# A change to a kernel

A Trainium2 kernel in raw Bass. Each change is traced through the code before it is run; then its result is given, and at the end why.

## The inputs

From the reference program:

~~~python
kernel_name = 'mk_lm_tower_d1_tok_ids256_r4_ae6283'
~~~

The reference program's inputs, by name, type and shape:

~~~text
x: int32 [2, 2048]
L0_tok_shared_embedding: float32 [12504, 64]
L0_tok_hash_weights_table: float32 [25000, 2]
L0_attn_Q: float32 [8, 64, 64]
L0_attn_E: float32 [8, 64, 64]
L0_ffn_ln1_w: float32 [64]
L0_ffn_ln2_w: float32 [64]
L0_ffn_wq: float32 [64, 64]
L0_ffn_wk: float32 [32, 64]
L0_ffn_wv: float32 [32, 64]
L0_ffn_wo: float32 [64, 64]
L0_ffn_router_w: float32 [8, 64]
L0_ffn_w1: float32 [8, 170, 64]
L0_ffn_w2: float32 [8, 64, 170]
L0_ffn_w3: float32 [8, 170, 64]
~~~

## The kernel

This version passes the check below. Parts that the changes do not touch are left out, as marked.

~~~python
from contextlib import ExitStack
import concourse.bass as bass
from concourse import mybir
F32 = mybir.dt.float32
BF16 = mybir.dt.bfloat16
I32 = mybir.dt.int32
U32 = mybir.dt.uint32
ALU = mybir.AluOpType
ACT = mybir.ActivationFunctionType
AX = mybir.AxisListType.X
P = 128
C = 64
NB, T = 2, 2048
BLK = 512
TPB = BLK // P
NBLK = NB * T // BLK
BPS = T // BLK
NT = NB * T // P
LH = 8
NPAIR = LH // 2
NH, NKV, HD = 4, 2, 16
VW = 32
NQK = (NH + NKV) * HD
NTERM = 6
KSC = NTERM * HD
KROWS = KSC + 3
QPART = [0, 0, 1, 1, 0, 2]
KPART = [0, 1, 0, 1, 2, 0]
NE, HID = 8, 170
EW = 32
NHID = NE * HID
NKT = (NHID + P - 1) // P
HASHP, HASHM, IC, NSPECIAL, VOCAB = 100003, 12500, 4, 4, 25000
HASH_A, HASH_B = (12345, 20011), (6789, 54321)
EPS_LN, EPS_RMS = 1e-5, 1e-6
NEG = -1e30
def at(n, k=1, per=1):
    return per * n + k + 1
def wait(eng, s, value):
    if not (isinstance(value, int) and value < 2):
        eng.wait_ge(s, value)
def bcast(ap, n):
    return ap.unsqueeze(len(ap.shape)).to_broadcast([*ap.shape, n])
def program(nc, ids, table, hash_w, lq, le, ln1, ln2, wqk, wrot, wv, wo, wr, w1, w3, w2, sel, cos, sin, out):
    with ExitStack() as ctx:
        def sb(name, shape, dt=F32):
            return ctx.enter_context(nc.sbuf_tensor(name, shape, dt))
        sems = []
        def sem(name, first=1):
            s = ctx.enter_context(nc.semaphore(name))
            if first:
                sems.append(s)
            return s
        ps = ctx.enter_context(nc.psum_tensor("ps", [P, 8, 512], F32))
        bank = [ps[:, i, :] for i in range(8)]
        parts_dram = nc.dram_tensor("qk_parts", (NBLK, NQK, 3, BLK), BF16, kind="Internal").ap()
# ... lines 57 to 63 left out
        Vn = sb("Vn", [P, NT, NKV * VW])
# ... lines 65 to 81 left out
        AB = sb("AB", [P, 2, BLK], BF16)
# ... lines 83 to 98 left out
        def weight3(name, n):
            return sb(name, [P, 3, n], BF16)
# ... lines 101 to 117 left out
        pexp = sb("pexp", [P, 2, NH, BLK])
# ... lines 119 to 130 left out
        WT = rp[:, :, :].bitcast(BF16).rearrange("p a (s t) -> p (a s) t", s=2)
# ... lines 132 to 139 left out
        rows_ok = sem("rows_ok")
        gathered = sem("gathered", first=0)
        emb_used = sem("emb_used")
        var_r = [sem(f"var_r{i}") for i in range(3)]
        xr_ok, x1_ok, split_ok, stacked, ab_ok = ([sem(f"{x}{i}") for i in range(2)] for x in ("xr_ok", "x1_ok", "split_ok", "stacked", "ab_ok"))
        sd_r = [sem(f"sd_r{i}") for i in range(3)]
        rr_ok, sum_ok = sem("rr_ok"), sem("sum_ok")
# ... lines 147 to 158 left out
        out_done = sem("out_done")
        qs_free = sem("qs_free")
        mx_ps, mx_ok, m3_ok, mt_ps, mrow_ok, m_in = sem("mx_ps"), sem("mx_ok"), sem("m3_ok"), sem("mt_ps"), sem("mrow_ok"), sem("m_in")
        st_ps, exp_ok, pv_ok = sem("st_ps"), sem("exp_ok"), sem("pv_ok")
        yT_ps, yT_ok, yn_ps, yn_ok = sem("yT_ps"), sem("yT_ok"), sem("yn_ps"), sem("yn_ok")
        xb_ok, xb1_ok, sb_ok, stb, abb_ok = sem("xb_ok"), sem("xb1_ok"), sem("sb_ok"), sem("stb"), sem("abb_ok")
        wo_ps, wo_ok = sem("wo_ps"), sem("wo_ok")
        var2_ok, sd2_ok = sem("var2_ok"), sem("sd2_ok")
        lg_ps, lg_ok, lm_ok, pe_ok, w_ok = sem("lg_ps"), sem("lg_ok"), sem("lm_ok"), sem("pe_ok"), sem("w_ok")
        WT_ps, WT_ok = sem("WT_ps"), sem("WT_ok")
        gu_ps, wb_ps, sg_ok, hu_ok, hh_ok, w2_done = sem("gu_ps"), sem("wb_ps"), sem("sg_ok"), sem("hu_ok"), sem("hh_ok"), sem("w2_done")
        eT_ok, en_ps, en_ok, fin_ok = sem("eT_ok"), sem("en_ps"), sem("en_ok"), sem("fin_ok")
        block = ctx.enter_context(nc.Block())
        outv = out.rearrange("b (t p) c -> p (b t) c", p=P)
        WEIGHTS = [(lq, lq3, NPAIR * P), (wqk, wqk3[:, :, 0:NQK], NQK), (wrot, wqk3[:, :, NQK:], NQK), (wv, wv3, NKV * HD),
                   (wo, wo3, C), (wr, wr3, NE), (w1, w13, NHID), (w3, w33, NHID)]
        WEIGHTS_A = 4
        STEPS = [(i, s) for i in range(NBLK) for s in range(TPB * (i % BPS + 1))]
        LAST = [max(g for g, (i, _) in enumerate(STEPS) if i == k) for k in range(NBLK)]
        UNITS = [(j, t, h, c) for j in range(NBLK) for t in range(TPB) for h in range(NH) for c in range(j % BPS + 1)]
        U_END = [sum(1 for u in UNITS if u[0] <= j) for j in range(NBLK)]
        def plan_units():
            due = [(LAST[j - 1] - 2, U_END[j]) for j in range(2, NBLK)]
            done, out = U_END[1], []
            for g in range(len(STEPS)):
                ahead = [-(-(u - done) // (d - g)) for d, u in due if d > g]
                n = max([0, *ahead])
                out.append((done, done + n))
                done += n
            return out
        IN_STEP = plan_units()
        EVENTS = [[] for _ in range(len(STEPS) + 8)]
        for j in range(2, NBLK):
            g = next(g for g, (_, u) in enumerate(IN_STEP) if u >= U_END[j])
            EVENTS[g + 1].append(("row", j))
        for i in range(NBLK):
            for d, e in enumerate(("norm", "y_copy", "y_stack", "y_product", "y_sum")):
                EVENTS[LAST[i] + 1 + d].append((e, i))
        ROOT = LAST[BPS - 1] + 6
        EVENTS[ROOT].append(("root", 0))
        EVENTS[ROOT + 1].append(("inverse", 0))
        for i, g in enumerate((2, 5, 10, 13)):
            for d, e in enumerate(("x_norm", "x_copy", "x_stack", "x_product", "x_keep")):
                EVENTS[ROOT + g + d].append((e, i))
        for d, e in ((20, "top_exp"), (21, "top_two")):
            EVENTS[ROOT + d].append((e, 0))
        for i in range(BPS):
            EVENTS[ROOT + 28 + i].append(("turn", i))
        EVENTS[-1] += [("root", 1), ("inverse", 1)]
        EVENTS_C = [[(e, i) for i in range(BPS + 2 * n, BPS + 2 * n + 2) for e in ("x_norm", "x_copy", "x_stack", "x_product", "x_keep")]
                    for n in range(2)]
        EVENTS_C.append([("top_exp", 1), ("top_two", 1)])
        EVENTS_C.append([("turn", i) for i in range(BPS, NBLK)])
        ROUND = {(e[0], i): r for r, (e, i) in enumerate([x for ev in (*EVENTS, *EVENTS_C) for x in ev if x[0] in ("y_copy", "x_copy")])}
        @block.sync
        def _(sp):
            for s in sems:
                sp.sem_inc(s, 1)
            sp.dma_start(xid[:, :], ids).then_inc(consts_in, 16)
            sp.dma_start(leS[:, :, :], le).then_inc(consts_in, 16)
            sp.dma_start(ln1b[:, :], ln1.to_broadcast([P, C])).then_inc(consts_in, 16)
            sp.dma_start(ln2b[:, :], ln2.to_broadcast([P, C])).then_inc(consts_in, 16)
            sp.dma_start(w2S[:, :, :], w2).then_inc(consts_in, 16)
            sp.dma_start(selb[:, :], sel).then_inc(consts_in, 16)
            def load_weights(first, last):
                for i in range(first, last):
                    src, _, n = WEIGHTS[i]
                    wait(sp, weight_free, at(i - 1))
                    sp.dma_start(wtmp[:, 0:n], src).then_inc(weight_in, 16)
            load_weights(0, WEIGHTS_A)
            with sp.Fori(0, NBLK) as n:
                sp.wait_ge(rope_ok, at(n, 0, 2))
                sp.dma_start(csb[:, 0, :], cos[:, bass.ts(n, BLK)]).then_inc(cs_in, 16)
                sp.dma_start(csb[:, 1, :], sin[:, bass.ts(n, BLK)]).then_inc(cs_in, 16)
                sp.wait_ge(parts_ok, at(n))
                sp.dma_start(parts_dram[bass.ts(n, 1), :, :, :].rearrange("a p s t -> (a p) s t"), qkp[:, :, :]).then_inc(parts_out, 16)
                sp.wait_ge(parts_out, at(n, 16, 16))
                for g in range(NTERM):
                    src = parts_dram[bass.ts(n, 1), 0:NH * HD, QPART[g], :].rearrange("a (h d) t -> d (a h) t", d=HD)
                    sp.dma_start(Qs[g * HD:(g + 1) * HD, bass.ts(n, 1), :, :].rearrange("p a h t -> p (a h) t"), src).then_inc(qk_in, 16)
                    src = parts_dram[bass.ts(n, 1), NH * HD:NQK, KPART[g], :].rearrange("a (h d) t -> d (a h) t", d=HD)
                    sp.dma_start(Ks[g * HD:(g + 1) * HD, bass.ts(n, 1), :, :].rearrange("p a h t -> p (a h) t"), src).then_inc(qk_in, 16)
            sp.wait_ge(qk_in, at(NBLK - 1, 12 * 16, 12 * 16))
            load_weights(WEIGHTS_A, len(WEIGHTS))
            with sp.Fori(0, NBLK) as n:
                sp.wait_ge(fin_ok, at(n))
                sp.dma_start(outv[:, bass.ts(n, TPB), :], fin[:, :, :]).then_inc(out_done, 16)
            sp.wait_ge(out_done, at(NBLK - 1, 16, 16))
        @block.gpsimd
        def _(pool):
            nc.gpsimd.memset(ident[:, :], 0.0)
            nc.gpsimd.memset(keep_t_ge_u[:, :], 1.0)
            nc.gpsimd.memset(Vn[:, :, :], 0.0)
            pool.drain()
            nc.gpsimd.memset(Ks[KSC:KROWS, :, :, :], 1.0)
# ... lines 254 to 273 left out
            def gather(n):
                wait(pool, emb_used, at(n, 0))
                for t in range(TPB):
                    for h in range(2):
                        pool.indirect_dma_start(emb[:, t, h, :], None, table,
                                                bass.IndirectOffsetOnAxis(ap=rows[:, n * TPB + t, h:h + 1], axis=0)).then_inc(gathered, 16)
                    pool.indirect_dma_start(embw[:, t, :], None, hash_w,
                                            bass.IndirectOffsetOnAxis(ap=rows[:, n * TPB + t, 2:3], axis=0)).then_inc(gathered, 16)
            def rotated(n):
                pool.wait_ge(rope_ok, at(n, 2, 2))
                wait(pool, parts_out, at(n, 0, 16))
                g.tensor_tensor(rp[:, 0, :], rp[:, 1, :], rp[:, 2, :], ALU.add)
                g.tensor_tensor(qkp[:, 0, :], rp[:, 1, :], rp[:, 2, :], ALU.add).then_inc(sum_ok, 1)
                pool.drain()
                g.tensor_tensor(rp[:, 3, :], rp[:, 0, :], qkp[:, 0, :], ALU.subtract)
                g.tensor_tensor(qkp[:, 1, :], rp[:, 0, :], qkp[:, 0, :], ALU.subtract)
                pool.drain()
                g.tensor_tensor(qkp[:, 2, :], rp[:, 3, :], qkp[:, 1, :], ALU.subtract).then_inc(parts_ok, 1)
# ... lines 292 to 313 left out
        def _(act):
            a = nc.scalar
            def split_copies(n, i, src):
                act.wait_ge(xr_ok[i], at(n))
                if i == 0:
                    wait(act, stacked[0], at(n - 1))
                    wait(act, stacked[1], at(n - 2))
                else:
                    if isinstance(n, int) and n == NBLK - 1:
                        act.wait_ge(stacked[1], at(n - 1))
                    else:
                        act.wait_ge(stacked[0], at(n + 1))
                a.activation(Sx[:, :, 0:C], src, ACT.Copy)
                a.activation(Sx[:, :, 2 * C:3 * C], src, ACT.Copy).then_inc(x1_ok[i], 1)
            def sqrt(n, i):
                act.wait_ge(var_r[i], at(n))
                a.activation(st[:, 2 + i, :], st[:, 2 + i, :], ACT.Sqrt).then_inc(sd_r[i], 1)
            def evac_ab(n, i):
                act.wait_ge(stacked[i], at(n))
                if i == 0:
                    wait(act, v_ps, at(n - 2))
                elif not (isinstance(n, int) and n == NBLK - 1):
                    act.wait_ge(qh_ps, at(n + 1, NPAIR, NPAIR))
                else:
                    act.wait_ge(v_ps, at(n - 1))
                a.activation(AB[:, :, :], bank[0].bitcast(BF16).rearrange("p (s t) -> p s t", s=2), ACT.Copy).then_inc(ab_ok[i], 1)
            def g_copy(n, c):
                act.wait_ge(g_ps, at(n, c + 1, TPB))
                a.activation(Gs[:, :, c * P:(c + 1) * P], bank[6 + c % 2].rearrange("p (a t) -> p a t", a=NPAIR),
                             ACT.Copy).then_inc(g_ok, 1)
            def v_copy(n):
                act.wait_ge(v_ps, at(n))
                act.wait_ge(v_ps, 1)
                a.activation(Vn[:, bass.ts(n, TPB), :].rearrange("p t (g w) -> p t g w", g=NKV)[:, :, :, 0:HD],
                             bank[1][:, 0:TPB * NKV * HD].rearrange("p (t g d) -> p t g d", t=TPB, g=NKV),
                             ACT.Copy).then_inc(v_ok, 1)
# ... lines 350 to 384 left out
            v_copy(NBLK - 1)
            def row(j):
                act.wait_ge(mt_ps, at(j))
                wait(act, m_in, at(j, 0, 48))
                a.activation(mrow[:, :], bank[6].bitcast(BF16)[0:3 * NH * TPB, 0:P], ACT.Copy).then_inc(mrow_ok, 1)
                act.wait_ge(mrow_ok, at(j))
                for g in range(3):
                    act.dma_start(Qs[KSC + g:KSC + g + 1, j, :, :].rearrange("p h (i t) -> p (h i) t", t=P),
                                  mrow[g * NH * TPB:(g + 1) * NH * TPB, :]).then_inc(m_in, 16)
            def norm(i):
                act.wait_ge(pv_ok, at(LAST[i]))
                wait(act, yn_ps, at(i - 1))
                a.activation(yT[:, :], bank[7], ACT.Copy).then_inc(yT_ok, 1)
            def first_split(r, src):
                wait(act, stb, at(r - 1))
                a.activation(Sx[:, :, 0:C], src, ACT.Copy)
                a.activation(Sx[:, :, 2 * C:3 * C], src, ACT.Copy).then_inc(xb1_ok, 1)
            def y_copy(i):
                act.wait_ge(yn_ok, at(i))
                first_split(ROUND["y", i], y_all[:, i * TPB:(i + 1) * TPB, :])
            def x_copy(i):
                act.wait_ge(xb_ok, at(i))
                first_split(ROUND["x", i], hn[:, :, :])
            def stack_copy(r, dst, misc):
                act.wait_ge(stb, at(r))
                a.activation(dst, bank[misc].bitcast(BF16).rearrange("p (s t) -> p s t", s=2), ACT.Copy).then_inc(abb_ok, 1)
            def y_stack(i):
                wait(act, wo_ps, at(i - 1))
                stack_copy(ROUND["y", i], AB[:, :, :], 6)
            def x_stack(i):
                stack_copy(ROUND["x", i], ABf[:, i, :, :], 6 if i < BPS else 7)
            def root(b):
                act.wait_ge(var2_ok, at(b))
                part = var2[:, b * (T // P):(b + 1) * (T // P)]
                a.activation(part, part, ACT.Sqrt).then_inc(sd2_ok, 1)
            def top_exp(b):
                act.wait_ge(lm_ok, at(b))
                part = slice(b * (T // P), (b + 1) * (T // P))
                a.activation(pr[:, part, :], lg[:, part, :], ACT.Exp).then_inc(pe_ok, 1)
            def turn(i):
                act.wait_ge(WT_ps, at(i))
                a.activation(WT[:, i, :], bank[6 if i < BPS else 7].bitcast(BF16)[0:3 * EW, 0:BLK], ACT.Copy).then_inc(WT_ok, 1)
            does = {"row": row, "norm": None, "y_copy": y_copy, "x_copy": x_copy, "y_stack": y_stack, "x_stack": x_stack,
                    "root": root, "top_exp": top_exp, "turn": turn}
            def events(found):
                for e, i in found:
                    if does.get(e):
                        does[e](i)
            row(0)
            row(1)
            act.wait_ge(parts_ok, at(NBLK - 1))
            for g, (i, s) in enumerate(STEPS):
                off = max(0, s - TPB * (i % BPS)) * P
                for hp in range(2):
                    act.wait_ge(st_ps, at(g, hp + 1, 2))
                    wait(act, pv_ok, at(g - 2))
                    a.activation(pexp[:, g % 2, 2 * hp:2 * hp + 2, off:], ps[:, 2 * hp:2 * hp + 2, off:], ACT.Exp,
                                 scale=float(HD) ** -0.5).then_inc(exp_ok, 1)
                events(EVENTS[g])
                if g == LAST[i]:
                    norm(i)
            for found in EVENTS[len(STEPS):]:
                events(found)
            def finish_copy(n):
                act.wait_ge(w2_done, at(n, NKT, NKT))
                wait(act, en_ps, at(n - 1))
                a.activation(yT[:, :], bank[6], ACT.Copy).then_inc(eT_ok, 1)
            def experts(n, q, found=()):
                for j in range(NKT):
                    m = min(P, NHID - j * P)
                    slot = (q + j) % 2
                    act.wait_ge(gu_ps, at(n, j + 1, NKT))
                    wait(act, hu_ok, at(n, j - 1, NKT))
                    a.activation(sg[0:m, slot, :], bank[slot][0:m, :], ACT.Silu).then_inc(sg_ok, 1)
                    if j == 0 and not (isinstance(n, int) and n == 0):
                        finish_copy(n - 1)
                    events(found[2 * j:2 * j + 2])
                events(found[2 * NKT:])
            experts(0, 0, EVENTS_C[0])
            experts(1, 1, EVENTS_C[1])
            experts(2, 0, EVENTS_C[2])
            experts(3, 1, EVENTS_C[3])
            with act.Fori(2, NBLK // 2) as p:
                experts(2 * p, 0)
# ... lines 469 to 471 left out
        def _(dve):
# ... lines 473 to 479 left out
            for s in range(1, NB + 1):
                v.memset(keep[:, s * BPS - 1:s * BPS], 0.0)
            dve.wait_ge(consts_in, at(0, 96, 16))
            v.tensor_scalar(dig[:, 0, :], xid[:, :], 63, None, ALU.bitwise_and)
            v.tensor_scalar(dig[:, 1, :], xid[:, :], 6, 63, ALU.logical_shift_right, ALU.bitwise_and)
            v.tensor_scalar(dig[:, 2, :], xid[:, :], 12, None, ALU.logical_shift_right)
            dve.drain()
            def reduce_mod(m):
# ... lines 488 to 535 left out
            def mean_square(n, i, x, eps):
                v.tensor_tensor(sq[:, :, :], x, x, ALU.mult)
                dve.drain()
                v.tensor_reduce(st[:, 1, :], sq[:, :, :], AX, ALU.add)
                dve.drain()
                v.tensor_scalar(st[:, 2 + i, :], st[:, 1, :], 1.0 / C, eps, ALU.mult, ALU.add).then_inc(var_r[i], 1)
            def inverse(n, i):
                dve.wait_ge(sd_r[i], at(n))
                v.reciprocal(st[:, 2 + i, :], st[:, 2 + i, :])
                dve.drain()
            def center(dst, x):
                v.tensor_reduce(st[:, 0, :], x, AX, ALU.add)
                dve.drain()
                v.tensor_scalar(st[:, 0, :], st[:, 0, :], -1.0 / C, None, ALU.mult)
                dve.drain()
                v.tensor_tensor(dst, x, bcast(st[:, 0, :], C), ALU.add)
                dve.drain()
            def split_rest(n, i, x):
                dve.wait_ge(x1_ok[i], at(n))
                v.tensor_tensor(res[:, :, :], x, Sx[:, :, 0:C], ALU.subtract)
                v.tensor_tensor(Sx[:, :, C:2 * C], x, Sx[:, :, 0:C], ALU.subtract)
                dve.drain()
                v.tensor_tensor(Sx[:, :, 3 * C:4 * C], res[:, :, :], Sx[:, :, C:2 * C], ALU.subtract).then_inc(split_ok[i], 1)
                dve.drain()
            def block_of(x, n):
                return x[:, bass.ds(n * TPB, TPB), :]
            def prep_embed(n):
                h0 = block_of(h_all, n)
                dve.wait_ge(gathered, 16 * 3 * TPB * (n + 1))
                v.tensor_tensor(t2[:, :, :, :], emb[:, :, :, :], bcast(embw[:, :, :], C), ALU.mult).then_inc(emb_used, 1)
                dve.drain()
                v.tensor_tensor(h0, t2[:, :, 0, :], t2[:, :, 1, :], ALU.add)
                dve.drain()
                center(xp, h0)
                mean_square(n, 0, xp, EPS_LN)
            def prep_norm(n):
                inverse(n, 0)
                v.tensor_tensor(rn[:, :, :], xp, bcast(st[:, 2, :], C), ALU.mult).then_inc(xr_ok[0], 1)
                dve.drain()
                split_rest(n, 0, rn[:, :, :])
            def post_add(n):
                h = block_of(h_all, n).rearrange("p (s m) d -> p m s d", s=2)
                dve.wait_ge(on_ps, at(n))
                v.tensor_tensor(h, h, bank[5][:, 0:2 * P].rearrange("p (m s d) -> p m s d", m=2, s=2), ALU.add).then_inc(on_ok, 1)
                dve.drain()
            def post_center(n):
                center(xc[:, :, :], block_of(h_all, n))
                mean_square(n, 1, xc[:, :, :], EPS_LN)
            def post_norm(n):
                inverse(n, 1)
                v.tensor_tensor(block_of(x_all, n), xc[:, :, :], bcast(st[:, 3, :], C), ALU.mult)
                dve.drain()
                mean_square(n, 2, block_of(x_all, n), EPS_RMS)
            def post_split(n):
                inverse(n, 2)
                v.tensor_tensor(xc[:, :, :], block_of(x_all, n), bcast(st[:, 4, :], C), ALU.mult)
                dve.drain()
                v.tensor_tensor(hn[:, :, :], xc[:, :, :], ln1b[:, :].unsqueeze(1).to_broadcast([P, TPB, C]), ALU.mult).then_inc(xr_ok[1], 1)
                dve.drain()
                split_rest(n, 1, hn[:, :, :])
            def post_rotate(n):
                dve.wait_ge(qk_ps, at(n))
                dve.wait_ge(cs_in, at(n, 32, 32))
                wait(dve, sum_ok, at(n, 0))
                v.tensor_tensor(rp[:, 1, :], bank[2][0:NQK, :], csb[:, 0, :], ALU.mult).then_inc(rope_ok, 1)
                v.tensor_tensor(rp[:, 2, :], bank[3][0:NQK, :], csb[:, 1, :], ALU.mult).then_inc(rope_ok, 1)
            def omega_mask(n, c):
                for e in range(2):
                    dve.wait_ge(om_ps, at(n, 2 * c + e + 1, 2 * TPB))
                    wait(dve, g_ps, at(n, c, TPB))
                    v.tensor_tensor(om[:, e, :, :], bank[4 + e].rearrange("p (a t) -> p a t", a=NPAIR),
                                    keep_t_ge_u[:, :].unsqueeze(1).to_broadcast([P, NPAIR, P]), ALU.mult).then_inc(om_ok, 1)
            def double_r(n):
                wait(dve, g_ps, at(n, 0, TPB))
                v.tensor_copy(rr[:, :, 0:C], rn[:, :, :]).then_inc(rr_ok, 1)
                v.tensor_copy(rr[:, :, C:2 * C], rn[:, :, :]).then_inc(rr_ok, 1)
# ... lines 612 to 656 left out
            post_norm(NBLK - 1)
            def maxima(first, last):
                for u in range(first, last):
                    j, t, h, c = UNITS[u]
                    k = j % BPS
                    w = BLK if c < k else (t + 1) * P
                    dve.wait_ge(mx_ps, at(u))
                    v.tensor_reduce(mxc[:, h, t, c:c + 1], bank[4 + u % 2][:, 0:w], AX, ALU.max).then_inc(mx_ok, 1)
                    if u + 1 < U_END[j]:
                        continue
                    dve.drain()
                    if k:
                        v.tensor_reduce(mneg[:, 0, :], mxc[:, :, :, 0:k + 1].rearrange("p h i c -> p (h i) c"), AX, ALU.max, negate=True)
                    else:
                        v.tensor_scalar(mneg[:, 0, :], mxc[:, :, :, 0].rearrange("p h i -> p (h i)"), -1.0, None, ALU.mult)
                    dve.drain()
                    wait(dve, mt_ps, at(j - 1))
                    v.tensor_copy(m3[:, 0, :], mneg[:, 0, :])
                    dve.drain()
                    v.tensor_tensor(mneg[:, 1, :], mneg[:, 0, :], m3[:, 0, :], ALU.subtract)
                    v.tensor_tensor(m3[:, 1, :], mneg[:, 0, :], m3[:, 0, :], ALU.subtract)
                    dve.drain()
                    v.tensor_tensor(m3[:, 2, :], mneg[:, 1, :], m3[:, 1, :], ALU.subtract).then_inc(m3_ok, 1)
                    dve.drain()
# ... lines 681 to 684 left out
            maxima(U_END[0], U_END[1])
            def norm(i):
                dve.wait_ge(yn_ps, at(i))
                yn = bank[6].rearrange("p (t h w) -> p t h w", t=TPB, h=NH)
                v.reciprocal(rden[:, :, :], yn[:, :, :, HD])
                dve.drain()
                v.tensor_tensor(y_all[:, i * TPB:(i + 1) * TPB, :].rearrange("p t (h d) -> p t h d", h=NH),
                                yn[:, :, :, 0:HD], bcast(rden[:, :, :], HD), ALU.mult).then_inc(yn_ok, 1)
                dve.drain()
            def later_splits(r, x):
                dve.wait_ge(xb1_ok, at(r))
                v.tensor_tensor(res[:, :, :], x, Sx[:, :, 0:C], ALU.subtract)
                v.tensor_tensor(Sx[:, :, C:2 * C], x, Sx[:, :, 0:C], ALU.subtract)
                dve.drain()
                v.tensor_tensor(Sx[:, :, 3 * C:4 * C], res[:, :, :], Sx[:, :, C:2 * C], ALU.subtract).then_inc(sb_ok, 1)
                dve.drain()
            def y_copy(i):
                later_splits(ROUND["y", i], y_all[:, i * TPB:(i + 1) * TPB, :])
            def x_copy(i):
                later_splits(ROUND["x", i], hn[:, :, :])
            def y_sum(i):
                x = x_all[:, i * TPB:(i + 1) * TPB, :]
                dve.wait_ge(wo_ps, at(i))
                v.tensor_tensor(x, x, bank[6][:, 0:TPB * C].rearrange("p (t c) -> p t c", t=TPB), ALU.add).then_inc(wo_ok, 1)
                dve.drain()
                v.tensor_tensor(sq[:, :, :], x, x, ALU.mult)
                dve.drain()
                v.tensor_reduce(var2[:, i * TPB:(i + 1) * TPB], sq[:, :, :], AX, ALU.add)
                dve.drain()
            def root(b):
                part = var2[:, b * (T // P):(b + 1) * (T // P)]
                v.tensor_scalar(part, part, 1.0 / C, EPS_RMS, ALU.mult, ALU.add).then_inc(var2_ok, 1)
            def inverse_root(b):
                part = var2[:, b * (T // P):(b + 1) * (T // P)]
                dve.wait_ge(sd2_ok, at(b))
                v.reciprocal(part, part)
                dve.drain()
            def x_norm(i):
                v.tensor_tensor(xc[:, :, :], x_all[:, i * TPB:(i + 1) * TPB, :], bcast(var2[:, i * TPB:(i + 1) * TPB], C), ALU.mult)
                dve.drain()
                v.tensor_tensor(hn[:, :, :], xc[:, :, :], ln2b[:, :].unsqueeze(1).to_broadcast([P, TPB, C]), ALU.mult).then_inc(xb_ok, 1)
                dve.drain()
            def x_keep(i):
                dve.wait_ge(lg_ps, at(i))
                v.tensor_copy(lg[:, i * TPB:(i + 1) * TPB, :],
                              bank[6 if i < BPS else 7][:, 0:TPB * NE].rearrange("p (t c) -> p t c", t=TPB)).then_inc(lg_ok, 1)
                dve.drain()
            def top_exp(b):
                part = slice(b * (T // P), (b + 1) * (T // P))
                v.tensor_reduce(cols[:, 0, part], lg[:, part, :], AX, ALU.max)
                dve.drain()
                v.tensor_tensor(lg[:, part, :], lg[:, part, :], bcast(cols[:, 0, part], NE), ALU.subtract).then_inc(lm_ok, 1)
                dve.drain()
            def top_two(b):
                part = slice(b * (T // P), (b + 1) * (T // P))
                rk = rank[:, :].unsqueeze(1).to_broadcast([P, T // P, NE])
# ... lines 741 to 748 left out
                for i in range(2):
                    v.tensor_reduce(c_[1 + i], p_, AX, ALU.max)
                    dve.drain()
                    v.tensor_tensor(t_, p_, bcast(c_[1 + i], NE), ALU.is_equal)
                    dve.drain()
                    v.tensor_tensor(t_, t_, rk, ALU.mult)
                    dve.drain()
                    v.tensor_reduce(c_[0], t_, AX, ALU.max)
                    dve.drain()
                    v.tensor_tensor(t_, t_, bcast(c_[0], NE), ALU.is_equal)
                    dve.drain()
                    if i == 0:
                        v.tensor_tensor(w_, t_, p_, ALU.mult)
                        dve.drain()
                        v.scalar_tensor_tensor(p_, t_, -2.0, p_, ALU.mult, ALU.add)
                        dve.drain()
                    else:
                        v.tensor_tensor(t_, t_, p_, ALU.mult)
                        dve.drain()
                        v.tensor_tensor(w_, t_, w_, ALU.add)
                        v.scalar_tensor_tensor(c_[0], c_[1], 1e-9, c_[2], ALU.add, ALU.add)
                        dve.drain()
                v.reciprocal(c_[3], c_[0])
                dve.drain()
                v.tensor_tensor(w_, w_, bcast(c_[3], NE), ALU.mult)
                dve.drain()
                v.tensor_copy(w3s[:, part, 0, 0:NE], w_)
                dve.drain()
                v.tensor_tensor(t_, w_, w3s[:, part, 0, 0:NE], ALU.subtract)
                v.tensor_tensor(w3s[:, part, 1, 0:NE], w_, w3s[:, part, 0, 0:NE], ALU.subtract)
                dve.drain()
                v.tensor_tensor(w3s[:, part, 2, 0:NE], t_, w3s[:, part, 1, 0:NE], ALU.subtract).then_inc(w_ok, 1)
                dve.drain()
            does = {"norm": norm, "y_copy": y_copy, "x_copy": x_copy, "y_sum": y_sum, "root": root, "inverse": inverse_root,
                    "x_norm": x_norm, "x_keep": x_keep, "top_exp": top_exp, "top_two": top_two}
            def events(found):
                for e, i in found:
                    if does.get(e):
                        does[e](i)
            for g in range(len(STEPS)):
                maxima(*IN_STEP[g])
                events(EVENTS[g])
            for found in EVENTS[len(STEPS):]:
                events(found)
            def finish(n):
                dve.wait_ge(en_ps, at(n))
                en = bank[7].rearrange("p (t s c) -> p t s c", t=TPB, s=2)
                v.tensor_tensor(xc[:, :, :], block_of(x_all, n), en[:, :, 0, :], ALU.add)
                dve.drain()
                v.tensor_tensor(sq[:, :, :], xc[:, :, :], en[:, :, 1, :], ALU.add).then_inc(en_ok, 1)
                dve.drain()
                wait(dve, out_done, at(n, 0, 16))
                v.tensor_tensor(fin[:, :, :], sq[:, :, :], block_of(h_all, n), ALU.add).then_inc(fin_ok, 1)
                dve.drain()
            def experts(n, q, found=()):
                for j in range(NKT):
                    m = min(P, NHID - j * P)
                    slot = (q + j) % 2
                    dve.wait_ge(sg_ok, at(n, j + 1, NKT))
                    v.tensor_tensor(hu[0:m, slot, :], sg[0:m, slot, :], bank[2 + slot][0:m, :], ALU.mult).then_inc(hu_ok, 1)
                    dve.drain()
                    dve.wait_ge(wb_ps, at(n, j + 1, NKT))
                    wait(dve, w2_done, at(n, j - 1, NKT))
                    v.tensor_tensor(hh[0:m, slot, :], hu[0:m, slot, :], bank[4 + slot][0:m, :], ALU.mult).then_inc(hh_ok, 1)
                    if j == 3 and not (isinstance(n, int) and n == 0):
                        finish(n - 1)
                    events(found[2 * j:2 * j + 2])
                events(found[2 * NKT:])
            experts(0, 0, EVENTS_C[0])
            experts(1, 1, EVENTS_C[1])
            experts(2, 0, EVENTS_C[2])
            experts(3, 1, EVENTS_C[3])
            with dve.Fori(2, NBLK // 2) as p:
                experts(2 * p, 0)
# ... lines 823 to 825 left out
        def _(pe):
            mm = nc.tensor.matmul
            def stack_transposes(n, i):
                pe.wait_ge(split_ok[i], at(n))
                if i == 0:
                    wait(pe, ab_ok[1], at(n - 2))
                elif isinstance(n, int) and n == NBLK - 1:
                    pe.wait_ge(ab_ok[1], at(n - 1))
                else:
                    pe.wait_ge(ab_ok[0], at(n + 1))
                dst = bank[0].bitcast(BF16).rearrange("p (s t) -> p s t", s=2)
                for t in range(TPB):
                    for s in range(2):
                        last = nc.tensor.transpose(dst[:, s, t * P:(t + 1) * P], Sx[:, t, s * P:(s + 1) * P], identb[:, :])
                last.then_inc(stacked[i], 1)
            def split3(dst, w, cols, x):
                for k in range(3):
                    last = mm(dst, w[:, k, cols], AB[:, k // 2, x], start=(k == 0), stop=(k == 2))
                return last
            def omega(n, c):
                for e, rT in enumerate((rTe, rTo)):
                    wait(pe, om_ok, at(n, 2 * (c - 1) + e + 1, 2 * TPB))
                    mm(bank[4 + e], rT[:, c * P:(c + 1) * P], qh[:, :, c * P:(c + 1) * P], start=True, stop=True).then_inc(om_ps, 1)
            def qk_products(n):
                pe.wait_ge(ab_ok[1], at(n))
                split3(bank[2][0:NQK, :], wqk3, slice(0, NQK), slice(0, BLK))
                split3(bank[3][0:NQK, :], wqk3, slice(NQK, 2 * NQK), slice(0, BLK)).then_inc(qk_ps, 1)
            def v_products(n):
                for t in range(TPB):
                    for k in range(3):
                        last = mm(bank[1][:, t * NKV * HD:(t + 1) * NKV * HD], AB[:, k // 2, t * P:(t + 1) * P], wv3[:, k, :],
                                  start=(k == 0), stop=(k == 2))
                last.then_inc(v_ps, 1)
            def main(n, post):
# ... lines 860 to 867 left out
                for p in range(NPAIR):
                    if p >= 2:
                        pe.wait_ge(qh_ok, at(n, p - 1, NPAIR))
                    split3(bank[2 + p % 2], lq3, slice(p * P, (p + 1) * P), slice(0, BLK)).then_inc(qh_ps, 1)
                pe.wait_ge(rT_ok, at(n))
                for c in range(TPB):
# ... lines 874 to 879 left out
                for c in range(TPB):
                    wait(pe, g_ok, at(n, c - 1, TPB))
                    mm(bank[6 + c % 2], Cd[:, c, :], qh[:, :, c * P:(c + 1) * P], start=True, stop=False).then_inc(inter_done, 1)
                    if c + 1 < TPB:
                        omega(n, c + 1)
# ... lines 885 to 909 left out
            with pe.Fori(1, NBLK) as n:
                main(n, True)
            def max_units(first, last):
                for u in range(first, last):
                    j, t, h, c = UNITS[u]
                    k = j % BPS
                    w = BLK if c < k else (t + 1) * P
                    pe.wait_ge(qk_in, at(j, 12 * 16, 12 * 16))
                    wait(pe, mx_ok, at(u - 2))
                    dst = bank[4 + u % 2]
                    last_mm = mm(dst[:, 0:w], Qs[0:KSC, j, h, t * P:(t + 1) * P], Ks[0:KSC, j - k + c, h // 2, 0:w], start=True, stop=(c < k))
                    if c == k:
                        last_mm = mm(dst[:, t * P:(t + 1) * P], identb[:, :], neg_t_lt_s[:, :], start=False, stop=True)
                    last_mm.then_inc(mx_ps, 1)
            reader = {}
            def take(b):
                if b in reader:
                    pe.wait_ge(*reader[b])
            def row(j):
                pe.wait_ge(m3_ok, at(j))
                take(6)
                nc.tensor.transpose(bank[6].bitcast(BF16)[0:3 * NH * TPB, 0:P], m3[:, :, :].rearrange("p g c -> p (g c)"),
                                    identb[:, :]).then_inc(mt_ps, 1)
                reader[6] = (mrow_ok, at(j))
            def score(g, hp):
                i, s = STEPS[g]
                d = s - TPB * (i % BPS)
                off = max(0, d) * P
                wait(pe, exp_ok, at(g - 1, hp + 1, 2))
                if s == 0 and hp == 0:
                    pe.wait_ge(m_in, at(i, 48, 48))
                for h in (2 * hp, 2 * hp + 1):
                    last = mm(ps[:, h, off:], Ks[:, i - i % BPS + s // TPB, hp, s % TPB * P:(s % TPB + 1) * P],
                              Qs[:, i, h, off:], start=True, stop=(d < 0))
                    if d >= 0:
                        last = mm(ps[:, h, off:off + P], identb[:, :], neg_s_gt_t[:, :], start=False, stop=True)
                last.then_inc(st_ps, 1)
            def weigh(g):
                i, s = STEPS[g]
                off = max(0, s - TPB * (i % BPS)) * P
                pe.wait_ge(exp_ok, at(g, 2, 2))
                if s == 0:
                    wait(pe, yT_ok, at(i - 1))
                for h in range(NH):
                    last = mm(bank[7][h * VW:(h + 1) * VW, off:], Vn[:, i // BPS * (T // P) + s, h // 2 * VW:(h // 2 + 1) * VW],
                              pexp[:, g % 2, h, off:], start=(s == 0), stop=(g == LAST[i]))
                last.then_inc(pv_ok, 1)
            def norm(i):
                pe.wait_ge(yT_ok, at(i))
                take(6)
                for t in range(TPB):
                    last = nc.tensor.transpose(bank[6][:, t * P:(t + 1) * P], yT[:, t * P:(t + 1) * P], ident[:, :])
                last.then_inc(yn_ps, 1)
                reader[6] = (yn_ok, at(i))
            def stack(r, b):
                pe.wait_ge(sb_ok, at(r))
                take(b)
                dst = bank[b].bitcast(BF16).rearrange("p (s t) -> p s t", s=2)
                for t in range(TPB):
                    for s in range(2):
                        last = nc.tensor.transpose(dst[:, s, t * P:(t + 1) * P], Sx[:, t, s * P:(s + 1) * P], identb[:, :])
                last.then_inc(stb, 1)
                reader[b] = (abb_ok, at(r))
            def y_stack(i):
                stack(ROUND["y", i], 6)
            def x_stack(i):
                stack(ROUND["x", i], 6 if i < BPS else 7)
            def y_product(i):
                pe.wait_ge(late_ok, at(0, 1))
                pe.wait_ge(abb_ok, at(ROUND["y", i]))
                take(6)
                for t in range(TPB):
                    for k in range(3):
                        last = mm(bank[6][:, t * C:(t + 1) * C], AB[:, k // 2, t * P:(t + 1) * P], wo3[:, k, :], start=(k == 0), stop=(k == 2))
                last.then_inc(wo_ps, 1)
                reader[6] = (wo_ok, at(i))
            def x_product(i):
                b = 6 if i < BPS else 7
                pe.wait_ge(late_ok, at(0, 2))
                pe.wait_ge(abb_ok, at(ROUND["x", i]))
                take(b)
                for t in range(TPB):
                    for k in range(3):
                        last = mm(bank[b][:, t * NE:(t + 1) * NE], ABf[:, i, k // 2, t * P:(t + 1) * P], wr3[:, k, :], start=(k == 0), stop=(k == 2))
                last.then_inc(lg_ps, 1)
                reader[b] = (lg_ok, at(i))
            def turn(i):
                b = 6 if i < BPS else 7
                pe.wait_ge(w_ok, at(i // BPS))
                take(b)
                for t in range(TPB):
                    last = nc.tensor.transpose(bank[b].bitcast(BF16)[0:3 * EW, t * P:(t + 1) * P],
                                               w3s[:, i * TPB + t, :, :].rearrange("p g e -> p (g e)"), identb[:, :])
                last.then_inc(WT_ps, 1)
                reader[b] = (WT_ok, at(i))
            does = {"row": row, "norm": norm, "y_stack": y_stack, "y_product": y_product, "x_stack": x_stack,
                    "x_product": x_product, "turn": turn}
            def events(found):
                for e, i in found:
                    if does.get(e):
                        does[e](i)
            pe.wait_ge(on_ok, at(NBLK - 1))
            max_units(0, U_END[0])
            stack_transposes(NBLK - 1, 1)
            row(0)
            qk_products(NBLK - 1)
            v_products(NBLK - 1)
            max_units(U_END[0], U_END[1])
            row(1)
            pe.wait_ge(rope_ok, at(NBLK - 1, 2, 2))
            pe.wait_ge(v_ok, at(NBLK - 1))
            for g in range(len(STEPS)):
                first, last = IN_STEP[g]
                half = (first + last) // 2
                score(g, 0)
                max_units(first, half)
                score(g, 1)
                if g:
                    weigh(g - 1)
                max_units(half, last)
                events(EVENTS[g])
            weigh(len(STEPS) - 1)
            for found in EVENTS[len(STEPS):]:
                events(found)
            pe.wait_ge(late_ok, at(0, 4))
            reader[7] = (yT_ok, at(NBLK - 1))
            pe.wait_ge(exp_ok, at(len(STEPS) - 1, 2, 2))
            pe.wait_ge(wo_ok, at(NBLK - 1))
            pe.wait_ge(WT_ok, at(BPS - 1))
            def gates(n, j, q):
                m = min(P, NHID - j * P)
                slot = (q + j) % 2
                wait(pe, hu_ok, at(n, j - 1, NKT))
                for dst, w in ((bank[slot], w13), (bank[2 + slot], w33)):
                    for i in range(3):
                        last = mm(dst[0:m, :], w[:, i, j * P:j * P + m], ABf[:, bass.ds(n, 1), i // 2, :].rearrange("p a t -> p (a t)"),
                                  start=(i == 0), stop=(i == 2))
                last.then_inc(gu_ps, 1)
                wait(pe, hh_ok, at(n, j - 1, NKT))
                mm(bank[4 + slot][0:m, :], selb[:, j * P:j * P + m], WT[:, bass.ds(n, 1), :].rearrange("p a t -> p (a t)"),
                   start=True, stop=True).then_inc(wb_ps, 1)
            def down(n, j, q):
                m = min(P, NHID - j * P)
                pe.wait_ge(hh_ok, at(n, j + 1, NKT))
                if j == 0:
                    wait(pe, eT_ok, at(n - 1))
                mm(bank[6][j % 2 * C:(j % 2 + 1) * C, :], w2S[0:m, j, :], hh[0:m, (q + j) % 2, :],
                   start=(j < 2), stop=(j >= NKT - 2)).then_inc(w2_done, 1)
            def finish(n):
                pe.wait_ge(eT_ok, at(n))
                if isinstance(n, int):
                    take(7)
                else:
                    pe.wait_ge(en_ok, at(n - 1))
                for t in range(TPB):
                    last = nc.tensor.transpose(bank[7][:, t * P:(t + 1) * P], yT[:, t * P:(t + 1) * P], ident[:, :])
                last.then_inc(en_ps, 1)
                reader[7] = (en_ok, at(n))
            def experts(n, q, found=()):
                for j in range(NKT):
                    gates(n, j, q)
                    if j:
                        down(n, j - 1, q)
                    elif not (isinstance(n, int) and n == 0):
                        down(n - 1, NKT - 1, 1 - q)
                    if j == 2 and not (isinstance(n, int) and n == 0):
                        finish(n - 1)
                    events(found[2 * j:2 * j + 2])
                events(found[2 * NKT:])
# ... lines 1079 to 1087 left out
def rope_tables():
    import numpy as np
    inv_freq = 1.0 / 10000.0 ** (np.arange(0, HD, 2, dtype=np.float32) / HD)
    freqs = np.outer(np.arange(T, dtype=np.float32), inv_freq)
    emb = np.concatenate([freqs, freqs], axis=-1)
    cos, sin = np.cos(emb).astype(np.float32), np.sin(emb).astype(np.float32)
    sin = np.concatenate([-sin[:, :HD // 2], sin[:, HD // 2:]], axis=-1)
    return [np.ascontiguousarray(np.tile(x.T, (NH + NKV, NB))) for x in (cos, sin)]
def kernel(x, L0_tok_shared_embedding, L0_tok_hash_weights_table, L0_attn_Q, L0_attn_E, L0_ffn_ln1_w, L0_ffn_ln2_w,
# ... lines 1097 to 1101 left out
    def twice(w):
        return np.concatenate([w, w], axis=0)
# ... lines 1104 to 1108 left out
    arrays = {
# ... lines 1110 to 1124 left out
        "sel": np.tile(np.arange(NKT * P)[None, :] // HID == np.arange(EW)[:, None], (3, 1)).astype(ml_dtypes.bfloat16),
# ... lines 1126 to 1130 left out
    args = [nc.dram_tensor(k, a.shape, mybir.dt.from_np(a.dtype), kind="ExternalInput").ap() for k, a in arrays.items()]
    out = nc.dram_tensor("out", (NB, T, C), F32, kind="ExternalOutput").ap()
# ... lines 1133 to 1136 left out
~~~

## The check

Each version is built for the chip and then run in the instruction-level simulator with its race detector on. The run must end, and the outputs must be finite and agree with the reference within bounds. A version can fail by a data race, a semaphore race, a deadlock, NaN or inf, wrong values, a read of memory that it has not written, or a refusal by the build. The simulator fills memory that was never written with NaN and refuses most reads of bytes that still belong to an earlier tile.

## Change 1, to the kernel above

~~~diff
--- before.py
+++ after.py
@@ -177,39 +177,82 @@
         LAST = [max(g for g, (i, _) in enumerate(STEPS) if i == k) for k in range(NBLK)]
         UNITS = [(j, t, h, c) for j in range(NBLK) for t in range(TPB) for h in range(NH) for c in range(j % BPS + 1)]
         U_END = [sum(1 for u in UNITS if u[0] <= j) for j in range(NBLK)]
+        def step_cost(g):
+            i, s = STEPS[g]
+            return (NH * 2 + 1) * (BLK - max(0, s - TPB * (i % BPS)) * P)
         def plan_units():
             due = [(LAST[j - 1] - 2, U_END[j]) for j in range(2, NBLK)]
             done, out = U_END[1], []
             for g in range(len(STEPS)):
-                ahead = [-(-(u - done) // (d - g)) for d, u in due if d > g]
-                n = max([0, *ahead])
+                ahead = [(u - done) * step_cost(g) / sum(map(step_cost, range(g, d))) for d, u in due if d > g]
+                n = int(max([0, *ahead]) + 0.999)
                 out.append((done, done + n))
                 done += n
             return out
         IN_STEP = plan_units()
-        EVENTS = [[] for _ in range(len(STEPS) + 8)]
+        FLUSH = 16
+        EVENTS = {e: [[] for _ in range(len(STEPS) + FLUSH)] for e in ("pe", "act", "dve")}
+        bank6_steps = set()
+        splits_free = 0
+        def put(name, i, **steps):
+            for engine, g in steps.items():
+                EVENTS[engine][g].append((name, i))
+        def free_step(g):
+            while g in bank6_steps:
+                g += 1
+            bank6_steps.add(g)
+            return g
+        def put_y(i, g):
+            nonlocal splits_free
+            put("norm", i, act=g + 1)
+            turned = free_step(g + 2)
+            copied = max(turned + 1, splits_free)
+            put("norm", i, pe=turned, dve=turned + 1)
+            stacked = free_step(copied + 2)
+            put("y_copy", i, act=copied, dve=copied + 2)
+            put("y_stack", i, pe=stacked, act=stacked + 1)
+            product = free_step(stacked + 2)
+            put("y_product", i, pe=product)
+            put("y_sum", i, dve=product + 1)
+            splits_free = stacked + 1
+            return product + 1
+        def put_x(i, g):
+            nonlocal splits_free
+            start = max(g, splits_free)
+            put("x_norm", i, dve=start)
+            stacked = free_step(start + 2)
+            put("x_copy", i, act=start, dve=start + 2)
+            put("x_stack", i, pe=stacked, act=stacked + 1)
+            product = free_step(stacked + 2)
+            put("x_product", i, pe=product)
+            put("x_keep", i, dve=product + 1)
+            splits_free = stacked + 1
+            return product + 1
         for j in range(2, NBLK):
-            g = next(g for g, (_, u) in enumerate(IN_STEP) if u >= U_END[j])
-            EVENTS[g + 1].append(("row", j))
-        for i in range(NBLK):
-            for d, e in enumerate(("norm", "y_copy", "y_stack", "y_product", "y_sum")):
-                EVENTS[LAST[i] + 1 + d].append((e, i))
-        ROOT = LAST[BPS - 1] + 6
-        EVENTS[ROOT].append(("root", 0))
-        EVENTS[ROOT + 1].append(("inverse", 0))
-        for i, g in enumerate((2, 5, 10, 13)):
-            for d, e in enumerate(("x_norm", "x_copy", "x_stack", "x_product", "x_keep")):
-                EVENTS[ROOT + g + d].append((e, i))
-        for d, e in ((20, "top_exp"), (21, "top_two")):
-            EVENTS[ROOT + d].append((e, 0))
+            g = free_step(next(g for g, (_, u) in enumerate(IN_STEP) if u >= U_END[j]))
+            put("row", j, pe=g, act=g + 1)
         for i in range(BPS):
-            EVENTS[ROOT + 28 + i].append(("turn", i))
-        EVENTS[-1] += [("root", 1), ("inverse", 1)]
+            summed = put_y(i, LAST[i])
+        put("root", 0, dve=summed, act=summed)
+        put("inverse", 0, dve=summed + 1)
+        routed = summed + 1
+        put_y(BPS, LAST[BPS])
+        for i in range(BPS):
+            routed = put_x(i, summed + 1)
+        put("top_exp", 0, dve=routed, act=routed + 1)
+        put("top_two", 0, dve=routed + 2)
+        for i in range(BPS):
+            g = free_step(routed + 4)
+            put("turn", i, pe=g, act=g + 1)
+        for i in range(BPS + 1, NBLK):
+            summed = put_y(i, LAST[i])
+        put("root", 1, dve=summed, act=summed)
+        put("inverse", 1, dve=summed)
         EVENTS_C = [[(e, i) for i in range(BPS + 2 * n, BPS + 2 * n + 2) for e in ("x_norm", "x_copy", "x_stack", "x_product", "x_keep")]
                     for n in range(2)]
         EVENTS_C.append([("top_exp", 1), ("top_two", 1)])
         EVENTS_C.append([("turn", i) for i in range(BPS, NBLK)])
-        ROUND = {(e[0], i): r for r, (e, i) in enumerate([x for ev in (*EVENTS, *EVENTS_C) for x in ev if x[0] in ("y_copy", "x_copy")])}
+        ROUND = {(e[0], i): r for r, (e, i) in enumerate([x for ev in (*EVENTS["act"], *EVENTS_C) for x in ev if x[0] in ("y_copy", "x_copy")])}
         @block.sync
         def _(sp):
             for s in sems:
@@ -424,7 +467,7 @@
             def turn(i):
                 act.wait_ge(WT_ps, at(i))
                 a.activation(WT[:, i, :], bank[6 if i < BPS else 7].bitcast(BF16)[0:3 * EW, 0:BLK], ACT.Copy).then_inc(WT_ok, 1)
-            does = {"row": row, "norm": None, "y_copy": y_copy, "x_copy": x_copy, "y_stack": y_stack, "x_stack": x_stack,
+            does = {"row": row, "norm": norm, "y_copy": y_copy, "x_copy": x_copy, "y_stack": y_stack, "x_stack": x_stack,
                     "root": root, "top_exp": top_exp, "turn": turn}
             def events(found):
                 for e, i in found:
@@ -440,10 +483,8 @@
                     wait(act, pv_ok, at(g - 2))
                     a.activation(pexp[:, g % 2, 2 * hp:2 * hp + 2, off:], ps[:, 2 * hp:2 * hp + 2, off:], ACT.Exp,
                                  scale=float(HD) ** -0.5).then_inc(exp_ok, 1)
-                events(EVENTS[g])
-                if g == LAST[i]:
-                    norm(i)
-            for found in EVENTS[len(STEPS):]:
+                events(EVENTS["act"][g])
+            for found in EVENTS["act"][len(STEPS):]:
                 events(found)
             def finish_copy(n):
                 act.wait_ge(w2_done, at(n, NKT, NKT))
@@ -785,10 +826,12 @@
                 for e, i in found:
                     if does.get(e):
                         does[e](i)
-            for g in range(len(STEPS)):
-                maxima(*IN_STEP[g])
-                events(EVENTS[g])
-            for found in EVENTS[len(STEPS):]:
+            for g, (first, last) in enumerate(IN_STEP):
+                half = (first + last) // 2
+                maxima(first, half)
+                events(EVENTS["dve"][g])
+                maxima(half, last)
+            for found in EVENTS["dve"][len(STEPS):]:
                 events(found)
             def finish(n):
                 dve.wait_ge(en_ps, at(n))
@@ -944,16 +987,19 @@
                     if d >= 0:
                         last = mm(ps[:, h, off:off + P], identb[:, :], neg_s_gt_t[:, :], start=False, stop=True)
                 last.then_inc(st_ps, 1)
-            def weigh(g):
+            def weigh(g, part):
                 i, s = STEPS[g]
                 off = max(0, s - TPB * (i % BPS)) * P
-                pe.wait_ge(exp_ok, at(g, 2, 2))
-                if s == 0:
-                    wait(pe, yT_ok, at(i - 1))
-                for h in range(NH):
-                    last = mm(bank[7][h * VW:(h + 1) * VW, off:], Vn[:, i // BPS * (T // P) + s, h // 2 * VW:(h // 2 + 1) * VW],
-                              pexp[:, g % 2, h, off:], start=(s == 0), stop=(g == LAST[i]))
-                last.then_inc(pv_ok, 1)
+                lo, hi = max(off, part * (BLK // 2)), (part + 1) * (BLK // 2) if s else (1 - part) * BLK
+                if part == 0:
+                    pe.wait_ge(exp_ok, at(g, 2, 2))
+                    if s == 0:
+                        wait(pe, yT_ok, at(i - 1))
+                for h in range(NH if lo < hi else 0):
+                    last = mm(bank[7][h * VW:(h + 1) * VW, lo:hi], Vn[:, i // BPS * (T // P) + s, h // 2 * VW:(h // 2 + 1) * VW],
+                              pexp[:, g % 2, h, lo:hi], start=(s == 0), stop=(g == LAST[i]))
+                if part == (1 if s else 0):
+                    last.then_inc(pv_ok, 1)
             def norm(i):
                 pe.wait_ge(yT_ok, at(i))
                 take(6)
@@ -1020,16 +1066,21 @@
             pe.wait_ge(v_ok, at(NBLK - 1))
             for g in range(len(STEPS)):
                 first, last = IN_STEP[g]
-                half = (first + last) // 2
+                stand = [first + (last - first) * k // 4 for k in range(5)]
                 score(g, 0)
-                max_units(first, half)
+                max_units(stand[0], stand[1])
                 score(g, 1)
+                max_units(stand[1], stand[2])
                 if g:
-                    weigh(g - 1)
-                max_units(half, last)
-                events(EVENTS[g])
-            weigh(len(STEPS) - 1)
-            for found in EVENTS[len(STEPS):]:
+                    weigh(g - 1, 0)
+                max_units(stand[2], stand[3])
+                if g:
+                    weigh(g - 1, 1)
+                max_units(stand[3], stand[4])
+                events(EVENTS["pe"][g])
+            weigh(len(STEPS) - 1, 0)
+            weigh(len(STEPS) - 1, 1)
+            for found in EVENTS["pe"][len(STEPS):]:
                 events(found)
             pe.wait_ge(late_ok, at(0, 4))
             reader[7] = (yT_ok, at(NBLK - 1))
~~~

### Trace

1. The hunks, in order.
- `step_cost` and `plan_units`: new split of `UNITS` over `STEPS`, weighted by cost.
- `EVENTS` becomes three lists (pe, act, dve) of 80+16 entries. `free_step` gives each PE use of bank 6 its own step, and `splits_free` spaces the users of `Sx`.
- `ROUND` is counted from the act list.
- Act: `norm` becomes an event (`yT`, bank 7, `pv_ok`, `yT_ok`).
- DVE: events move between two halves of `maxima`.
- PE: `weigh` is cut into two column halves (bank 7, `pexp`, `pv_ok`), and `max_units` into quarters (banks 4, 5).

2. Sizes. Steps per block are 4, 8, 12, 16, twice, so `len(STEPS)` = 80 and LAST = 3, 11, 23, 39, 43, 51, 63, 79. Due steps for j=2..7 are 9, 21, 37, 41, 49, 61. Could float rounding miss one? At g = d-1 the sum holds one cost, so `ahead` is (u-done)*c/c, an exact integer, and `int(x+0.999)` returns it. Every due is met by step d-1. Each ratio is at most 1, so the last target is not overshot.

3. Rows. The latest row steps on PE are 8, 20, 36, 40, 48, 60, with act one later. `row` now runs in the step that finishes its units. It waits for `m3_ok`, which DVE raises in `maxima(half, last)` of that step. PE has issued all those units before its events, and DVE events of step g need only PE events up to g-1. Score for block j begins at LAST[j-1]+1, after act has issued the row DMAs, and waits on `m_in`. This closes.

4. `weigh`, s=0 (g=0): part 0 has lo=0 and hi=(1-0)*512=512, so four matmuls with `start=True` each cover a whole 32-partition quadrant, and `pv_ok` rises. Part 1 has lo=256, hi=0: no matmul, no increment.
For s>0 with off=0: columns 0:256, then 256:512. Off=256: part 0 is empty (256<256 false) and part 1 is 256:512. Off=384: part 1 is 384:512. The increment is in part 1, where `last` is always set. So there is one increment per g.
The Trainium skill's PSUM page says `first_mm` clears the bank over the written quadrants. Only s=0 does that, once per head, so the halves accumulate onto written columns.

5. Could act overwrite `pexp` between the halves? `wait(act, pv_ok, at(g-2))` needs the increment of part 1, and the TensorE page has matmuls complete in program order, so part 0 is done too. Act `norm` waits `at(LAST[i])`, whose s is at least 3, so both halves are in. The next s=0 waits for `yT_ok, at(i-1)`.

6. Placement by hand, with the rows at their latest steps.
- y0: norm act 4, PE 5, DVE 6; copy 6; stack 8, taken by row 2, so 9; product 11; sum 12.
- y3: turned 41, copy 42, stack 44, product 46, sum 47. Root 0 is at 47, inverse at 48.
- y4: act 44, PE 45, copy 46, stack 49, product 51, sum 52; splits free at 50.
- x0: 50, stack 52, product 54. x1: 53, 55, 57. x2: 56, 58, 61. x3: 59, 62, 64, keep 65.
- top_exp DVE 65, act 66; top_two 67; turns on PE 69 to 72.
- y5: act 52, PE 53, DVE 54, copy 63, stack 65, product 67. y6: act 64, PE 66, copy 67, stack 73, product 75.
- y7: act 80, PE 81, copy 82, stack 84, product 86, sum 87. The lists end at 95, so no index overruns.

7. Does the round order agree on all engines? Copies on act are at 6, ..., 46, 50, 53, 56, 59, 63, 67, 82. DVE runs each two steps later, and PE stacks are 49, 52, 55, 58, 62, 65, 73, 84. A new copy starts no earlier than `stacked + 1`, so a delay by `free_step` cannot swap two rounds. Counts on `stb`, `sb_ok`, `xb1_ok` and `abb_ok` match `ROUND`.

8. Buffers. `Sx` is rewritten by act after `wait(act, stb, at(r - 1))`, and by DVE after `xb1_ok`. `hn` is rewritten by `x_norm(i+1)`, after DVE's own `later_splits(i)`, which waited for the act copy. `AB` is rewritten after `wo_ps, at(i - 1)`; for y4, act 50 needs product 46, already issued. `yT` waits for `yn_ps`. The late read of `y_all` for y5 touches its own slice, which no printed later event rewrites. Some aliases stand in left-out lines and are not judged; `WT` over `rp` is guarded by act's `parts_ok` wait and DVE's rotation is long past.

9. Deadlock, the main question. `weigh(g-1, 1)` now follows `max_units` up to `stand[3]`, past DVE's half. At g = LAST[i]+1 act `norm` waits for that part 1, hence for DVE to leave its events of step g. Does a DVE event wait for an act event of the same step? `later_splits` waits for a copy two steps earlier, inverse 0 for act 47 from 48, top_two for act 66 from 67. Only inverse 1 waits for the same step, 87, in the flush, where no unit remains; its act root needs `var2_ok`, which DVE raises just before. DVE's other waits are for PE events of g-1 or earlier. No cycle.

10. Are the first-half units sound too? `stand[2]` equals `half`, so DVE needs only units issued before `weigh(g-1, 0)`. Score hp=1 precedes them and waits for exp of g-1. PE events at g wait for act or DVE at g or earlier, and both can reach those with PE's scores and units already issued.

11. Crowded steps. Step 66: act runs top_exp (`lm_ok` from DVE 65), then y5's stack copy; PE norm 6 takes bank 6 after `abb_ok`. Step 67: DVE runs top_two (`pe_ok` from act 66), then norm 6; PE's y5 product takes bank 6 after `yn_ok`. Act's y6 copy waits for that same `yn_ok`. All resolve.

12. Names and handover. `stacked` inside `put_y` and `put_x` is local, so the semaphore list survives. In the experts, bank 6 starts after `wo_ok` of block 7 and `WT_ok`, and `reader[7]` holds `yT_ok` of block 7. `var2` of batch 1 is inverted at 87, after all its sums.

13. Weighing. No fault was found. The riskiest change is part 1 of `weigh` behind third-quarter units while act's `norm` needs it. It closes because DVE's events in loop steps look only at earlier act steps, and `if part == (1 if s else 0)` keeps one `pv_ok` per step. Left-out aliases are the remaining doubt. The forecast is a pass.

Verdict before the run: it passes the check (chance of passing: 88 in 100).

### Result

The version passed the check.

## Why change 1 passed

A near version deadlocked:

~~~text
DeadlockException: Deadlock detected!
simulate(): machine quiescent with 28 timeline(s) still parked — deadlock:
  core 0 I-2658: parked on SemWait { wait: SyncWait { sync_type: semaphore, id: 153, ant_name: Some("mx_ps"), wait_mode: sem_ge_imm, wait_value: Some(104), wait_reg: None }, receive_overhead_ns: 7 }
  core 0 I-4853: parked on SemWait { wait: SyncWait { sync_type: semaphore, id: 170, ant_name: Some("abb_ok"), wait_mode: sem_ge_imm, wait_value: Some(2), wait_reg: None }, receive_overhead_ns: 29 }
[cut]
~~~

From that version to this one:

~~~diff
--- before.py
+++ after.py
@@ -191,28 +191,62 @@
             return out
         IN_STEP = plan_units()
-        FLUSH = 12
-        X_AT = (10, 13, 16, 19)
+        FLUSH = 16
         EVENTS = {e: [[] for _ in range(len(STEPS) + FLUSH)] for e in ("pe", "act", "dve")}
-        def put(chain, i, g):
-            for d, engine, name in chain:
-                EVENTS[engine][g + d].append((name, i))
-        Y_CHAIN = [(1, "act", "norm"), (2, "pe", "norm"), (3, "dve", "norm"), (3, "act", "y_copy"), (5, "dve", "y_copy"),
-                   (5, "pe", "y_stack"), (6, "act", "y_stack"), (7, "pe", "y_product"), (8, "dve", "y_sum")]
-        X_CHAIN = [(0, "dve", "x_norm"), (0, "act", "x_copy"), (2, "dve", "x_copy"), (2, "pe", "x_stack"), (3, "act", "x_stack"),
-                   (4, "pe", "x_product"), (5, "dve", "x_keep")]
+        bank6_steps = set()
+        splits_free = 0
+        def put(name, i, **steps):
+            for engine, g in steps.items():
+                EVENTS[engine][g].append((name, i))
+        def free_step(g):
+            while g in bank6_steps:
+                g += 1
+            bank6_steps.add(g)
+            return g
+        def put_y(i, g):
+            nonlocal splits_free
+            put("norm", i, act=g + 1)
+            turned = free_step(g + 2)
+            copied = max(turned + 1, splits_free)
+            put("norm", i, pe=turned, dve=turned + 1)
+            stacked = free_step(copied + 2)
+            put("y_copy", i, act=copied, dve=copied + 2)
+            put("y_stack", i, pe=stacked, act=stacked + 1)
+            product = free_step(stacked + 2)
+            put("y_product", i, pe=product)
+            put("y_sum", i, dve=product + 1)
+            splits_free = stacked + 1
+            return product + 1
+        def put_x(i, g):
+            nonlocal splits_free
+            start = max(g, splits_free)
+            put("x_norm", i, dve=start)
+            stacked = free_step(start + 2)
+            put("x_copy", i, act=start, dve=start + 2)
+            put("x_stack", i, pe=stacked, act=stacked + 1)
+            product = free_step(stacked + 2)
+            put("x_product", i, pe=product)
+            put("x_keep", i, dve=product + 1)
+            splits_free = stacked + 1
+            return product + 1
         for j in range(2, NBLK):
-            g = next(g for g, (_, u) in enumerate(IN_STEP) if u >= U_END[j])
-            put([(1, "pe", "row"), (1, "act", "row")], j, g)
-        for i in range(NBLK):
-            put(Y_CHAIN, i, LAST[i])
-        ROOT = LAST[BPS - 1] + 8
-        ROOTS = [(0, "dve", "root"), (0, "act", "root"), (1, "dve", "inverse")]
-        put(ROOTS, 0, ROOT)
-        for i, g in enumerate(X_AT):
-            put(X_CHAIN, i, LAST[BPS - 1] + g)
-        put([(0, "dve", "top_exp"), (1, "act", "top_exp"), (2, "dve", "top_two")], 0, LAST[BPS - 1] + X_AT[-1] + 6)
+            g = free_step(next(g for g, (_, u) in enumerate(IN_STEP) if u >= U_END[j]))
+            put("row", j, pe=g, act=g + 1)
         for i in range(BPS):
-            put([(0, "pe", "turn"), (1, "act", "turn")], i, LAST[BPS - 1] + X_AT[-1] + 10 + i)
-        put(ROOTS, 1, len(STEPS) + FLUSH - 2)
+            summed = put_y(i, LAST[i])
+        put("root", 0, dve=summed, act=summed)
+        put("inverse", 0, dve=summed + 1)
+        routed = summed + 1
+        put_y(BPS, LAST[BPS])
+        for i in range(BPS):
+            routed = put_x(i, summed + 1)
+        put("top_exp", 0, dve=routed, act=routed + 1)
+        put("top_two", 0, dve=routed + 2)
+        for i in range(BPS):
+            g = free_step(routed + 4)
+            put("turn", i, pe=g, act=g + 1)
+        for i in range(BPS + 1, NBLK):
+            summed = put_y(i, LAST[i])
+        put("root", 1, dve=summed, act=summed)
+        put("inverse", 1, dve=summed)
         EVENTS_C = [[(e, i) for i in range(BPS + 2 * n, BPS + 2 * n + 2) for e in ("x_norm", "x_copy", "x_stack", "x_product", "x_keep")]
                     for n in range(2)]
~~~

The weak point is bank 6 shared by `row` and the `stack` events. The near version put `row` on PE and act in one step. Recounting `plan_units`, which both versions share, gives 97 units done after step 8, so `U_END[2]` = 96 is met there and row 2 lands in step 9.

Y_CHAIN put PE's `y_stack` of block 0 in step 8 and act's in step 9, behind row 2, since rows were put first. PE's row ran `take(6)`, waiting for `abb_ok` at 2. Act's row waited for `mt_ps` from that PE row, with the `stack_copy` that raises `abb_ok` behind it. This is a cycle; the waiting engines are likely, since the message names none.

The number 104 fits: step 9 ends at unit 102, and DVE in step 10 waits for `mx_ps` at 102 + 2.

Now `put("row", j, pe=g, act=g + 1)` and `free_step` give each PE use of bank 6 its own step, with its reader at most one later. Row 2 takes 8, the stack moves to 9, and its copy on act is in 10. Act waits only for PE events of earlier steps. The rule, that no in-order engines may wait on each other in a ring, comes from the code and the message.

The trace in hindsight. The forecast was right. Step 10 with step 3's "act one later" carries it; the order of `row` against the bank 6 copy on act was never set out. Step 6 assumed "the rows at their latest steps". Row 2 at 8 and row 3 at 20 hold, but row 4 falls at 25, row 5 at 31 and row 6 at 43. So "y4: act 44, PE 45, copy 46, stack 49, product 51, sum 52; splits free at 50" is false for the real schedule: stack 48, product 50, sum 51, splits free 49. The placements from x0 to y6, the lists in step 7, step 8's "act 50", step 9's "act 66 from 67" (really 65 from 66) and step 11's crowded steps rest on that guess; row 7 at 60 and the steps of y7 hold. Three smaller statements are false too, without harm. Step 3 has DVE raise `m3_ok` in `maxima(half, last)`, but for rows 4 and 6 the last unit (175 of 174 to 178, 255 of 255 to 256) lies in `maxima(first, half)`. Step 9 says part 1 of `weigh` waits "for DVE to leave its events of step g": no step has more than 7 units, and the last unit before `stand[3]` waits only for the unit two before it, which is in DVE's first half, so the risk that step 13 names is smaller than stated. Step 10 says "Score hp=1 precedes them", but the units of the first quarter are issued before it. The result settles the doubt about left-out aliases for the simulator only; a chip was not run.

To carry over. When events of in-order engines are placed by step and share a PSUM bank, check for each pair in one step that no engine queues the copy that frees the bank behind a wait for the bank's next writer. Compute the real steps from the planner.
